# A change to a kernel

A Trainium2 kernel in raw Bass. Each change is traced through the code before it is run; then its result is given, and at the end why.

## The inputs

The reference program's inputs, by name, type and shape:

~~~text
x: float32 [8, 384, 32, 32]
L0_conv_qkvo_w: float32 [1536, 384, 1, 1]
L0_conv_qkvo_b: float32 [1536]
L0_conv_lepe_w: float32 [384, 1, 5, 5]
L0_conv_lepe_b: float32 [384]
L0_conv_proj_w: float32 [384, 384, 1, 1]
L0_conv_proj_b: float32 [384]
L1_conv_x_proj_weight: float32 [4, 44, 384]
L1_conv_dt_projs_weight: float32 [4, 384, 12]
L1_conv_dt_projs_bias: float32 [4, 384]
L1_conv_A_logs: float32 [1536, 16]
L1_conv_Ds: float32 [1536]
L1_conv_ln_weight: float32 [384]
L1_conv_ln_bias: float32 [384]
L2_conv_offset: float32 [48, 2]
L3_conv_wq: float32 [192, 384]
L3_conv_bq: float32 [192]
L3_conv_wk: float32 [192, 384]
L3_conv_bk: float32 [192]
L3_conv_wv: float32 [384, 384]
L3_conv_bv: float32 [384]
L3_conv_w_proj: float32 [384, 384]
L3_conv_b_proj: float32 [384]
L3_conv_bn_gamma: float32 [384]
L3_conv_bn_beta: float32 [384]
L3_conv_bn_mean: float32 [384]
L3_conv_bn_var: float32 [384]
L3_conv_w_se1: float32 [96, 384]
L3_conv_b_se1: float32 [96]
L3_conv_w_se2: float32 [384, 96]
L3_conv_b_se2: float32 [384]
~~~

## The kernel

This version passes the check below. Parts that the changes do not touch are left out, as marked.

~~~python
import numpy as np
import concourse.bass as bass
from concourse import mybir
from contextlib import ExitStack
F32 = mybir.dt.float32
ACT = mybir.ActivationFunctionType
ALU = mybir.AluOpType
AX = mybir.AxisListType
B, C, HH, WW = 8, 384, 32, 32
L = HH * WW
P = 128
NC = C // P
LB = L // P
HALF = 512
HEADS, HD = 12, 32
# ... lines 16 to 23 stand in the diff
SLOTS = 4
STEPS1 = K * NC * N
# ... lines 26 to 31 left out
SE = C // 4
# ... lines 33 to 35 left out
VEC = {n: i for i, n in enumerate(
    ["bq", "bk", "bv", "bo", "lepe_b", "proj_b", "D0", "D1", "D2", "D3", "ln_w", "ln_b",
     "dtb0", "dtb1", "dtb2", "dtb3", "bv3", "bproj3", "gamma", "beta", "mean", "var", "bse2"])}
NV = len(VEC)
DIRS = [(1, 0), (1, 1), (0, 0), (0, 1)]
# ... lines 41 to 48 stand in the diff
def slot_used(i):
    k, n = i // N, i % N
    return PER * k + NC * GN_ * (n // GN_) + (NC - 1) * GN_ + n % GN_
def scan_events(first, last):
# ... lines 53 to 60 left out
        for kind, lag, late in (("h", 1, 0.91), ("z", LAG, 0.92)):
# ... lines 62 to 77 left out
        for hf in range(2):
# ... lines 79 to 90 left out
        for kind, late in (("B", 1.0), ("C", 2.3)):
# ... lines 92 to 109 left out
def late_events():
    ev = [(0.5 + 1.6 * q, ("sh", q)) for q in range(6)]
# ... lines 112 to 126 left out
        at = 38.0 + u + (3.0 if u > 4 else 0.0)
# ... lines 128 to 130 left out
    for hf in range(2):
        for m in range(NC):
            at = 43.5 + 7.0 * hf + m
            ev += [(at, ("y3", NC * hf + m)), (at + 0.7, ("Y3", NC * hf + m))]
    ev += [(49.0, ("w3b",))] + [(53.3 + 0.7 * c, ("x3l", c)) for c in range(NC)]
    ev += [(54.1, ("p1",)), (54.5, ("p2",)), (55.1, ("p3",)), (55.5, ("p4",)), (56.1, ("p5",)), (56.3, ("p6",)),
# ... lines 137 to 142 stand in the diff
    ev += [(59.7 + 0.5 * i, ("qk", i)) for i in range(6)] + [(60.3 + 0.5 * i, ("Qk", i)) for i in range(6)]
# ... lines 144 to 169 stand in the diff
    ev += [(at + 3.3 + 0.5 * m, ("vo", m)) for m in range(NC)] + [(at + 3.9 + 0.5 * m, ("Vo", m)) for m in range(NC)]
    ev += [(at + 4.8, ("rg", 0)), (at + 5.0, ("rg", 1)), (at + 6.0, ("rg", 2))]
    ev += [(at + 6.1 + 0.5 * m, ("p0", m)) for m in range(NC)] + [(at + 6.7 + 0.5 * m, ("x1", m)) for m in range(NC)]
    ev += norm_events("scan", at + 8.0)
    return ev + [(at + 8.5 + 0.7 * c, ("x1s", c)) for c in range(NC)]
SCAN_KINDS = ("s", "a", "h", "z", "y", "m", "x", "d", "l", "t", "W", "K", "B", "C")
NORM_KINDS = ("ns", "nm", "nd", "nv", "ne", "nn")
# ... lines 177 to 190 stand in the diff
    return out
def is_late(ev):
    return ev[0] in LATE or (ev[0] in NORM_KINDS and ev[1] in ("blur", "attn3"))
# ... lines 194 to 200 stand in the diff
    seen = {("x", 0): 2, ("d", 0): 2 * NC if first else 2 * (NC - 1), ("x", 1): 0, ("d", 1): 0}
    out = []
    for ev in order:
        if ev[0] in "xd":
            out.append((side, None, None))
            side = None
# ... lines 207 to 211 left out
        elif ev == ("p2",) or (ev[0] in IN_BANK0 and ev[1] in IN_BANK0[ev[0]]):
            out.append((None, xs, ds))
            side, xs, ds = ev, None, None
        else:
# ... lines 216 to 233 stand in the diff
        ident = sb("ident", P)
        group_avg = sb("group_avg", NC * NC * P)
        vecs = sb("vecs", NV * NC)
        vec96 = sb("vec96", 5)
        lepe_w = sb("lepe_w", NC * 25)
# ... lines 239 to 258 left out
        K1 = 1024
        SIDE = 31 * K1
        R_ = sb("R", SIDE + 19840)
        ps = ctx.enter_context(nc.psum_tensor("ps", [P, 8, HALF], F32))
# ... lines 263 to 265 left out
        def side(at, words):
            return R_[:, SIDE + at:SIDE + at + words]
        def vec(name, c):
            i = VEC[name] * NC + c
            return vecs[:, i:i + 1]
        def banks(b):
            return ps[:, b:b + 2, :].rearrange("p b n -> p (b n)")
# ... lines 273 to 280 left out
        decay = [reg((21 + i) * K1, K1) for i in range(3)]
        state = [reg((24 + i) * K1, K1) for i in range(HELD)]
        xdbl = reg(30 * K1, K1)
        drive = banks(6)
        xa0 = chunks(side(3072, 3 * K1))
# ... lines 286 to 296 stand in the diff
        XA = chunks(side(15744, 3 * K1))
        XC = chunks(side(0, 3 * K1))
        ylast = blocks(side(3072, 3 * K1))
        gel = [side(6144 + c * K1, K1) for c in range(NC)]
        xn2 = chunks(side(3072, 3 * K1))
# ... lines 302 to 311 left out
        q3 = side(9216, 2 * K1).rearrange("p (c l) -> p c l", c=2)
# ... lines 313 to 321 left out
        nmx4, sums4, diff4 = (a[:, :].rearrange("p (r b f) -> p r b f", r=GH, b=LB) for a in (nmx, sums, diff))
# ... lines 323 to 370 left out
        s_ps = sem("scores_for_max", GROUPS0 * SB)
        s_max = sem("rowmax_ready", GROUPS0 * SB)
        s_sum = sem("half_sums_ready", GROUPS0 * SB)
        n_df = sem("max_differences_ready", GROUPS0)
        n_ex = sem("max_differences_exp", GROUPS0)
        n_l = sem("row_sums_ready", GROUPS0)
        n_ln = sem("row_logs_ready", GROUPS0)
        q2_in = sem("qk_moved", 16 * (4 + 8 * GROUPS0))
        mr_in = sem("maxrow_moved", 64 * GROUPS0)
# ... lines 380 to 391 stand in the diff
        vo_ps = sem("gate_projected", NC)
        vo_sb = sem("gate_evacuated", NC)
        r_sb = sem("gated_result_ready", NC)
        p0_ps = sem("proj0_in_psum", NC)
        x1 = sem("x1_ready", NC)
# ... lines 397 to 401 left out
        b_ld = [sem(f"b_row_loaded{i}", 16 * K * N // SLOTS) for i in range(SLOTS)]
        c_ld = [sem(f"c_row_loaded{i}", 16 * K * N // SLOTS) for i in range(SLOTS)]
# ... lines 404 to 462 left out
        block = ctx.enter_context(nc.Block())
        def img3(a, img):
            return a[img].rearrange("(c p) l -> p c l", p=P)
        def transposed(ap):
            return ap.rearrange("p (h w) -> p w h", w=WW)
# ... lines 468 to 474 stand in the diff
                              ("row_index", R_[:, 0:1]), ("col_row", R_[:, 32:64])]:
                sp.dma_start(dst, t[name]).then_inc(c_in.h, 16)
            with nc.allow_non_contiguous_dma(reason="48 offsets, once"):
                for q in range(4):
                    src = t["offset"][q * PG:(q + 1) * PG, :].rearrange("g d -> (g d)")
                    sp.dma_start(R_[32 * q:32 * q + 32, 64:64 + 2 * PG],
                                 src[None, :].to_broadcast([32, 2 * PG])).then_inc(c_in.h, 16)
                src = t["offset"].rearrange("g d -> (g d)")
                sp.dma_start(R_[:, 96:96 + 2 * POS], src[None, :].to_broadcast([P, 2 * POS])).then_inc(c_in.h, 16)
            def scan(img, kind, k, first=False):
                if kind == "W":
                    at = 64 * (k % 2)
                    sp.wait_ge(xd_sb.h, xd_sb.at(img, 2 * k + 2))
                    sp.dma_start(bc_d[k], xdbl[at:at + 2 * N, :]).then_inc(bc_st.h, 16)
                if kind == "K":
                    at = 64 * (k % 2) + 32
                    sp.wait_ge(bc_st.h, bc_st.at(img, 16 * (k + 1)))
                    sp.dma_start(w_dt[at:at + R, :], t["w_dt"][:, k * C:(k + 1) * C]).then_inc(wd_in.h, 16)
                if kind == "B":
# ... lines 494 to 496 left out
                    elif not first:
                        sp.wait_ge(b_sb.h, b_sb.at(img - 1, slot_used(i - SLOTS + K * N) + 1))
                    row = bc_d[i // N, i % N:i % N + 1, :]
                    sp.dma_start(rows_b[i % SLOTS], row.to_broadcast([P, L])).then_inc(b_ld[i % SLOTS].h, 16)
# ... lines 501 to 554 left out
            def early(img, kind, c=0, j=0, first=False):
# ... lines 556 to 563 left out
                if kind == "q2":
                    g = c
                    if g == 0:
                        sp.wait_ge(s_ps.h, s_ps.at(img, 1))
                        for pair in range(2):
# ... lines 569 to 578 stand in the diff
                    sp.wait_ge(n_row.h, n_row.at(img, g + 1))
                    for r in range(GH):
# ... lines 581 to 594 stand in the diff
                    sp.dma_start(img3(t["out"], img)[:, c, :], XA[:, c, :]).then_inc(x1_st.h, 16)
            for c in range(NC):
                early(0, "xa", c, first=None)
# ... lines 598 to 628 left out
        def _(pe):
            def group_mean(src, col):
                for m in range(NC):
                    near = [a for a in range(NC) if abs(a - m) < 2]
                    for a in near:
                        mm = pe.matmul(ps[:, 3, col + m:col + m + 1], ga[:, a, m, :], src[:, a:a + 1],
                                       start=a == near[0], stop=a == near[-1])
                return mm
            def project(dst, lhs, rhs, parts=P):
                for hf in range(2):
                    for c in range(NC):
                        mm = pe.matmul(dst[0:parts, hf * HALF:(hf + 1) * HALF], lhs[:, c], rhs(c, hf),
# ... lines 641 to 644 left out
            def turn_blocks(bank, src):
                for b in range(LB):
                    mm = pe.matmul(ps[:, bank + b // 4, (b % 4) * P:(b % 4 + 1) * P], src(b), ident[:, :],
                                   start=True, stop=True, is_transpose=True)
                return mm
# ... lines 650 to 654 left out
            def after_side(img, ev):
# ... lines 656 to 674 left out
                if kind == "vt":
                    pe.wait_ge(vt_sb.h, vt_sb.at(img + 1, n))
                if kind == "S":
# ... lines 678 to 683 stand in the diff
                    pe.wait_ge(vo_sb.h, vo_sb.at(img + 1, n))
                if kind == "p0":
                    pe.wait_ge(x1.h, x1.at(img + 1, n))
            def norm(img, kind, which):
                if which == "attn0" and kind == "nm":
                    pe.wait_ge(g0_stat.h, g0_stat.at(img, 1))
                    group_mean(gn0_t[:, 0:3], 0).then_inc(g0_mean.h, 1)
                if which == "attn0" and kind == "nv":
                    pe.wait_ge(g0_dev.h, g0_dev.at(img, 1))
                    group_mean(gn0_t[:, 16:19], 8).then_inc(g0_var.h, 1)
                if which == "scan" and kind == "nm":
                    pe.wait_ge(gu_stat.h, gu_stat.at(img, 1))
                    group_mean(gnu_t[:, 0:3], 0).then_inc(gu_mean.h, 1)
                if which == "scan" and kind == "nv":
                    pe.wait_ge(gu_dev.h, gu_dev.at(img, 1))
                    group_mean(gnu_t[:, 16:19], 8).then_inc(gu_var.h, 1)
                if which in ("blur", "attn3") and kind == "nm":
                    pe.wait_ge(gn_stat.h, gn_stat.at(img, 1 + (which == "attn3")))
                    group_mean(gn_t[:, 0:3], 0).then_inc(gn_mean.h, 1)
                if which in ("blur", "attn3") and kind == "nv":
                    pe.wait_ge(gn_dev.h, gn_dev.at(img, 1 + (which == "attn3")))
                    group_mean(gn_t[:, 16:19], 8).then_inc(gn_var.h, 1)
            def early(img, kind, a=0, j=0, scans=1, first=False):
# ... lines 707 to 710 left out
                if kind == "qk":
# ... lines 712 to 716 left out
                    project(banks(2 * (a % 2)), w0a[:, :, a * P:(a + 1) * P], rows_of(xa0)).then_inc(qk_ps.h, 1)
                if kind == "vt":
# ... lines 719 to 723 left out
                    for c in range(NC):
                        mm = pe.matmul(ps[:, b % 2, 0:C], xa0[:, c, b * P:(b + 1) * P], w0a[:, c, 2 * C:3 * C],
# ... lines 726 to 788 stand in the diff
                        pe.wait_ge(t_exp.h, t_exp.at(img, GROUPS0 * TB))
# ... lines 790 to 796 stand in the diff
                if kind == "p0":
# ... lines 798 to 800 left out
                    if m == 2:
                        pe.wait_ge(x1.h, x1.at(img, 1))
                    project(banks(2 * (m % 2)), wp0[:, :, m * P:(m + 1) * P], rows_of(heads)).then_inc(p0_ps.h, 1)
            wx = w_xproj[:, :].rearrange("p (c k r) -> p c k r", c=NC, k=K)
            def scan(img, kind, k, u=0, first=False):
# ... lines 806 to 809 left out
                if kind == "m":
                    c = u
                    pe.wait_ge(y_sb.h, y_sb.at(img, STEPS1 // 2 // GN_ - NC + c + 1))
                    turn_blocks(4, lambda b: ysum[:, b, c * P:(c + 1) * P]).then_inc(mg_ps.h, 1)
                    pe.wait_ge(mg_sb.h, mg_sb.at(img, c + 1))
                    turn_blocks(4, lambda b: turned[:, b * P:(b + 1) * P]).then_inc(mg_tp.h, 1)
                if kind == "x":
# ... lines 817 to 822 left out
                    for c in range(NC):
                        rhs = U[:, c, :]
                        rhs = transposed(rhs)[:, u * 16:u * 16 + 16, :] if cols else rhs[:, u * HALF:(u + 1) * HALF]
                        mm = pe.matmul(ps[0:XR, 0, :], wx[:, c, cols + 2 * back, :], rhs, start=c == 0, stop=c == NC - 1)
                    mm.then_inc(xd_ps.h, 1)
                if kind == "d":
                    c, hf = u // 2, u % 2
# ... lines 830 to 1000 left out
        def _(act):
            act.wait_ge(c_in.h, 16 * 14)
            act.activation(negA[:, :], negA[:, :], ACT.Exp).then_inc(pre_a.h, 1)
            act.wait_ge(pre_v.h, 1)
            for which, n in enumerate((PG, POS)):
                at = 1024 + which * 8192
                for lo, wide in [(at, n * 32)] + [(at + 2048 + 64 * j, n) for j in range(5)]:
                    act.activation(R_[:, lo:lo + wide], R_[:, lo:lo + wide], ACT.Exp, scale=-2.0).then_inc(pre_a.h, 1)
            act.wait_ge(pre_v.h, 3)
            def early(img, kind, a=0, j=0, scans=1, first=False):
                if kind == "Qk":
# ... lines 1012 to 1015 left out
                    if i < 3:
                        act.activation(q4[:, i, :], banks(2 * (i % 2)), ACT.Identity, bias=qb[:, i:i + 1], scale=SC0)\
                            .then_inc(qk_sb.h, 1)
                    else:
# ... lines 1020 to 1031 stand in the diff
                if kind == "N4":
# ... lines 1033 to 1062 stand in the diff
                    act.wait_ge(vo_ps.h, vo_ps.at(img, m + 1))
                    if m == 2:
                        act.wait_ge(r_sb.h, r_sb.at(img, 1))
                    act.activation(gate0[m % 2], banks(2 * (m % 2)), ACT.Identity, bias=vec("bo", m)).then_inc(vo_sb.h, 1)
            def scan(img, kind, k, u=0, first=False):
# ... lines 1068 to 1071 left out
                if kind == "x":
# ... lines 1073 to 1078 left out
                    act.activation(xdbl[at:at + XR, u * HALF:(u + 1) * HALF], ps[0:XR, 0, :], ACT.Copy).then_inc(xd_sb.h, 1)
                if kind == "d":
                    c, hf = u // 2, u % 2
# ... lines 1082 to 1085 left out
                    act.activation(dt[:, c, hf * HALF:(hf + 1) * HALF], ps[:, 0, :], ACT.Relu,
                                   bias=vec(f"dtb{cols + 2 * back}", c))
                    act.activation(part, ps[:, 0, :], ACT.Abs, bias=vec(f"dtb{cols + 2 * back}", c)).then_inc(dt_abs.h, 1)
                    act.drain()
                    act.activation(part, part, ACT.Exp, scale=-1.0)
                if kind == "l":
                    act.drain()
                    act.activation(dtu[:, u, :], dtu[:, u, :], ACT.Ln, bias=1.0).then_inc(dt_ln.h, 1)
# ... lines 1094 to 1114 left out
            def late(img, kind, u=0):
# ... lines 1116 to 1149 left out
                if kind == "Y3":
                    hf, m = u // NC, u % NC
                    act.wait_ge(y3_ps.h, y3_ps.at(img, u + 1))
                    act.activation(y3[:, m, hf * HALF:(hf + 1) * HALF], ps[:, 2 + m % 2, :], ACT.Identity,
                                   bias=vec("bv3", m), accum_out=se_t[:, u:u + 1]).then_inc(y3_sb.h, 1)
# ... lines 1155 to 1192 left out
        def _(pool):
# ... lines 1194 to 1197 left out
            def norm(img, which):
                if which == "attn0":
                    pool.wait_ge(g0_eps.h, g0_eps.at(img, 1))
                    pool.tensor_tensor(gn0_t[:, 32:35], gn0_t[:, 24:27], half_neg[:, 0:3], ALU.pow).then_inc(g0_rstd.h, 1)
                if which == "scan":
                    pool.wait_ge(gu_eps.h, gu_eps.at(img, 1))
                    pool.tensor_tensor(gnu_t[:, 32:35], gnu_t[:, 24:27], half_neg[:, 0:3], ALU.pow).then_inc(gu_rstd.h, 1)
# ... lines 1205 to 1210 stand in the diff
                    cols, back = DIRS[k]
                    pool.wait_ge(dt_sum.h, dt_sum.at(img, k * NC + c + 1))
# ... lines 1213 to 1216 left out
                    pool.tensor_tensor(d_out, d_in, u_in, ALU.mult).then_inc(dt_sb.h, 1)
                if kind == "h":
                    i, k, c, n = place(k)
                    slot = (k * N + n) % SLOTS
                    if c == 0:
                        pool.wait_ge(c_ld[slot].h, c_ld[slot].at(img, 16 * ((k * N + n) // SLOTS + 1)))
# ... lines 1223 to 1225 left out
                    pool.tensor_tensor(state[i % HELD], state[i % HELD], rows_c[slot], ALU.mult).then_inc(hc_sb.h, 1)
            def late(img, kind, u=0):
                if kind == "ln1":
                    pool.wait_ge(ln_st.h, ln_st.at(img, 1))
# ... lines 1230 to 1237 stand in the diff
            for ev in in_order(scan_events(True, False), early_events()):
                if ev[0] in "th":
# ... lines 1240 to 1251 stand in the diff
                if ev[0] in "th":
                    scan(B - 1 + ev[1], ev[0], *ev[2:])
                elif is_late(ev):
# ... lines 1255 to 1261 left out
        def _(v):
# ... lines 1263 to 1266 left out
            for which, (n, off) in enumerate(((PG, R_[:, 64:64 + 2 * PG].rearrange("p (g d) -> p g d", d=2)[:, :, 1]),
# ... lines 1268 to 1299 left out
                for j in range(5):
                    ins = v.tensor_tensor(taps[j], taps[j], taps[j], ALU.mult)
# ... lines 1302 to 1340 left out
            v.tensor_tensor(bvl, vec3("bv"), vec3("lepe_b"), ALU.add)
# ... lines 1342 to 1362 left out
            def normalize(dst, src, t):
                for c in range(NC):
                    ins = v.tensor_scalar(dst[:, c, :], src[:, c, :], t[:, 3 + c:4 + c], t[:, 32 + c:33 + c],
                                          ALU.subtract, ALU.mult)
                return ins
            def norm(img, kind, which):
                if which == "attn0":
                    if kind == "ns":
                        v.wait_ge(xa_in.h, xa_in.at(img, 16 * NC))
                        channel_stats(xa0, gn0_t).then_inc(g0_stat.h, 1)
                    if kind == "nd":
                        v.wait_ge(g0_mean.h, g0_mean.at(img, 1))
                        deviation(gn0_t).then_inc(g0_dev.h, 1)
                    if kind == "ne":
                        v.wait_ge(g0_var.h, g0_var.at(img, 1))
                        var_eps(gn0_t).then_inc(g0_eps.h, 1)
                    if kind == "nn":
                        v.wait_ge(g0_rstd.h, g0_rstd.at(img, 1))
                        normalize(xa0, xa0, gn0_t).then_inc(g0_out.h, 1)
                if which == "scan":
                    if kind == "ns":
                        v.drain()
                        channel_stats(XA, gnu_t).then_inc(gu_stat.h, 1)
                    if kind == "nd":
                        v.wait_ge(gu_mean.h, gu_mean.at(img, 1))
                        deviation(gnu_t).then_inc(gu_dev.h, 1)
                    if kind == "ne":
                        v.wait_ge(gu_var.h, gu_var.at(img, 1))
                        var_eps(gnu_t).then_inc(gu_eps.h, 1)
                    if kind == "nn":
                        v.wait_ge(gu_rstd.h, gu_rstd.at(img, 1))
                        normalize(U, XA, gnu_t).then_inc(gu_out.h, 1)
                if which in ("blur", "attn3"):
                    g = int(which == "attn3")
                    if kind == "ns":
                        v.drain()
                        channel_stats(XC, gn_t).then_inc(gn_stat.h, 1)
                    if kind == "nd":
                        v.wait_ge(gn_mean.h, gn_mean.at(img, g + 1))
                        deviation(gn_t).then_inc(gn_dev.h, 1)
                    if kind == "ne":
                        v.wait_ge(gn_var.h, gn_var.at(img, g + 1))
                        var_eps(gn_t).then_inc(gn_eps.h, 1)
                    if kind == "nn":
                        v.wait_ge(gn_rstd.h, gn_rstd.at(img, g + 1))
                        normalize((xn2, xn3)[g], XC, gn_t).then_inc(gn_out.h, 1)
# ... lines 1409 to 1411 left out
            def early(img, kind, a=0, j=0, scans=1):
                if kind in ("ns", "nd", "ne", "nn"):
                    norm(img, kind, a)
                if kind == "Vt":
                    v.wait_ge(vt_ps.h, vt_ps.at(img, a + 1))
                    v.tensor_copy(vT[:, a, :], ps[:, a % 2, 0:C]).then_inc(vt_sb.h, 1)
# ... lines 1418 to 1427 stand in the diff
                    v.drain()
                    v.tensor_tensor(diff4, nmax3[:, :, :, None].to_broadcast([P, GH, LB, 2]), nmx4, ALU.subtract)\
                        .then_inc(n_df.h, 1)
                if kind == "N3":
                    v.wait_ge(s_sum.h, s_sum.at(img, SB * (a + 1)))
# ... lines 1433 to 1435 left out
                    v.tensor_reduce(logs3, diff4, AX.X, ALU.add).then_inc(n_l.h, 1)
# ... lines 1437 to 1440 left out
                if kind == "M":
                    v.wait_ge(n_ps.h, n_ps.at(img, a + 1))
                    v.tensor_copy(nrow[:, :], ps[:, 0, 0:P]).then_inc(n_row.h, 1)
                if kind == "xn":
                    v.wait_ge(xb_in.h, xb_in.at(img, 16 * NC))
                    normalize(xn0, xn0, gn0_t).then_inc(g0_again.h, 1)
                if kind == "rg":
# ... lines 1448 to 1454 stand in the diff
                    m = a
                    if m == 0:
                        v.wait_ge(xr_in.h, xr_in.at(img, 16 * NC))
                    v.wait_ge(p0_ps.h, p0_ps.at(img, m + 1))
                    v.scalar_tensor_tensor(XA[:, m, :], banks(2 * (m % 2)), vec("proj_b", m), XA[:, m, :],
                                           ALU.add, ALU.add).then_inc(x1.h, 1)
            def scan(img, kind, k, u=0, first=False):
# ... lines 1462 to 1475 left out
                if kind == "s":
                    i, k, c, n = place(k)
                    slot = (k * N + n) % SLOTS
                    if c == 0:
                        v.wait_ge(b_ld[slot].h, b_ld[slot].at(img, 16 * ((k * N + n) // SLOTS + 1)))
# ... lines 1481 to 1652 left out
~~~

## The check

Each version is built for the chip and then run in the instruction-level simulator with its race detector on. The run must end, and the outputs must be finite and agree with the reference within bounds. A version can fail by a data race, a semaphore race, a deadlock, NaN or inf, wrong values, a read of memory that it has not written, or a refusal by the build. The simulator fills memory that was never written with NaN and refuses most reads of bytes that still belong to an earlier tile.

## Change 1, to the kernel above

~~~diff
--- before.py
+++ after.py
@@ -16,8 +16,9 @@
 SC0 = HD ** -0.5
 GH = 4
 GROUPS0 = HEADS // GH
-SB = 4 * LB
-TB = 2 * LB * (GH // 2)
+SB = 2 * LB * GH
+TB = 2 * LB * GH
+TAPS = 25
 K, R, N = 4, 12, 16
 XR = R + 2 * N
 GN_ = 4
@@ -41,8 +42,8 @@
 DIRS = [(1, 0), (1, 1), (0, 0), (0, 1)]
 PER = STEPS1 // K
 AHEAD = 1.25
-S_STEPS, N_STEPS, T_STEPS = 9, 3, 20
-DIAGS = 8
+S_FIRST, S_STEPS, T_STEPS, T_LAST = 12.0, 25.0, 28.0, 22.0
+DIAGS = 4
 def place(i):
     k, u = i // PER, i % PER
     return i, k, u // GN_ % NC, GN_ * (u // (NC * GN_)) + u % GN_
@@ -137,6 +138,18 @@
            (57.1, ("p7",))]
     ev += [(57.5 + 0.5 * m, ("f", m)) for m in range(NC)] + [(58.1 + 0.5 * m, ("fx", m)) for m in range(NC)]
     return ev + [(58.9 + 0.7 * c, ("out", c)) for c in range(NC)]
+def first_pass(g, at, steps, late_max, late_sum):
+    ev = []
+    for n in range(SB):
+        t = at + n * steps / SB
+        ev += [(t, ("S", SB * g + n)), (t + late_max, ("R", SB * g + n)), (t + late_sum, ("P", SB * g + n))]
+    ev += [(at + 3.0, ("q2", g))] + ([(at + 3.5, ("k2", 0))] if g == 0 else [])
+    at += steps + 0.4
+    return ev + [(at, ("N1", g)), (at + 0.02, ("N2", g)), (at + 0.7, ("N3", g)), (at + 0.72, ("N4", g)), (at + 1.4, ("N5", g)),
+                 (at + 1.45, ("N", g)), (at + 2.0, ("M", g)), (at + 2.1, ("mr", g)), (at + 2.15, ("tv", g)),
+                 (at + (2.2 if g == 0 else 3.0), ("pv", g))]
+def second_bank(a):
+    return 2 if a < (GROUPS0 - 1) * TB else (2, 0, 1)[a % TB % 3]
 def early_events():
     ev = [(53.0 + 0.6 * c, ("xa", c)) for c in range(NC)] + [(55.0 + 0.8 * j, ("w0", j)) for j in range(3)]
     ev += norm_events("attn0", 55.0)
@@ -144,26 +157,28 @@
     ev += [(62.6 + 0.3 * b, ("vt", b)) for b in range(LB)] + [(63.2 + 0.3 * b, ("Vt", b)) for b in range(LB)]
     ev += [(65.9, ("vz",))]
     at = 66.0
+    ev += first_pass(0, at, S_FIRST, 0.15, 0.32)
+    at += S_FIRST + 2.8
     for g in range(GROUPS0):
-        for n in range(SB):
-            t = at + n * S_STEPS / SB
-            ev += [(t, ("S", SB * g + n)), (t + 0.30, ("R", SB * g + n)), (t + 0.32, ("P", SB * g + n))]
-        ev += [(at + (3.0 if g == 0 else 0.3), ("q2", g))]
-        at += S_STEPS + 0.1
-        ev += [(at, ("N1", g)), (at + 0.02, ("N2", g)), (at + 0.7, ("N3", g)), (at + 0.72, ("N4", g)), (at + 1.5, ("N5", g)),
-               (at + 1.55, ("N", g)), (at + 2.0, ("M", g)), (at + 2.1, ("mr", g))]
-        ev += [(at + 0.3, ("tv", g)), (at + 0.4, ("pv", g))]
-        at += N_STEPS - 0.1
-        apart = T_STEPS / TB
+        last = g == GROUPS0 - 1
+        steps = T_LAST if last else T_STEPS
+        if not last:
+            ev += first_pass(g + 1, at + 0.4, S_STEPS, 0.35, 0.60)
+        apart = steps / TB
         for j in range(TB):
             t = at + apart * j
-            ev += [(t, ("T", TB * g + j)), (t + 0.02, ("E", TB * g + j))]
-            if j % 2:
-                ev += [(t + apart + 0.01, ("V", (TB * g + j) // 2))]
-        ev += [(at + 0.5 + 0.7 * j, ("dg", g, j)) for j in range(25)]
-        ev += [(at + 4 * apart + 0.7 * j + 0.3, ("dw", g, j)) for j in range(25)]
-        ev += [(at + T_STEPS + apart + 0.2, ("O", g))]
-        at += T_STEPS + 1
+            ev += [(t, ("T", TB * g + j)), (t + (1.0 if last else 0.5) * apart + 0.005, ("E", TB * g + j))]
+            if j % GH == GH - 1:
+                ev += [(t + 2.2 * apart, ("V", (TB * g + j) // GH))]
+        half = steps / 2
+        for hf in range(2):
+            for j in range(TAPS):
+                t = at + half * hf + 6.4 * apart + (half - 5 * apart) * j / TAPS
+                ev += [(t - 1.6, ("dg", g, TAPS * hf + j)), (t, ("dw", g, TAPS * hf + j))]
+            ev += [(at + half * (hf + 1) + 1.8 * apart, ("O", 2 * g + hf))]
+        at += steps + 0.2
+        ev += [(at, ("k2", g + 1))] if not last else []
+        at += 1.2
     ev += [(at - 0.3 + 0.5 * c, ("xb", c)) for c in range(NC)] + [(at + 1.1, ("wg",))]
     ev += [(at + 2.9 + 0.5 * c, ("xr", c)) for c in range(NC)]
     ev += [(at + 3.1, ("xn",))]
@@ -177,14 +192,16 @@
 EARLY = frozenset(e[0] for _, e in early_events() if e[0] not in NORM_KINDS)
 LATE = frozenset(e[0] for _, e in late_events() if e[0] not in NORM_KINDS)
 def in_order(*groups):
+    readers = {"S": "P", "T": "E", "tv": "pv", "N": "M", "qk": "Qk", "vt": "Vt", "vo": "Vo", "p0": "x1", "lt": "gl", "m2": "M2",
+               "q3": "Q3", "v3": "V3", "s3": "e3", "f": "fx", "p2": "p3"}
     out, reader, put_off = [], None, []
     for _, ev in sorted((pe for g in groups for pe in g), key=lambda pe: pe[0]):
         if ev[0] in "xd" and reader is not None:
             put_off.append(ev)
             continue
         out.append(ev)
-        if ev[0] == "T" or (ev[0] == "S" and ev[1] % 2 == 0):
-            reader = ("E" if ev[0] == "T" else "P", ev[1])
+        if ev == ("p2",) or (ev[0] in IN_BANK0 and ev[1] in IN_BANK0[ev[0]]):
+            reader = (readers[ev[0]], *ev[1:])
         if ev == reader:
             out += put_off
             reader, put_off = None, []
@@ -194,7 +211,8 @@
 def is_early(ev):
     return ev[0] in EARLY or (ev[0] in NORM_KINDS and ev[1] in ("attn0", "scan"))
 IN_BANK0 = {"lt": (0, 2), "m2": (0, 2, 4), "q3": (0, 2), "v3": range(0, LB, 2), "s3": range(LB), "f": (0, 2),
-            "qk": (0, 2, 4), "vt": range(0, LB, 2), "S": range(0, GROUPS0 * SB, 2), "N": range(GROUPS0), "T": range(GROUPS0 * TB),
+            "qk": (0, 2, 4), "vt": range(0, LB, 2), "S": range(0, GROUPS0 * SB, 2), "N": range(GROUPS0), "tv": range(GROUPS0),
+            "T": [a for a in range(GROUPS0 * TB) if second_bank(a) == 0],
             "vo": (0, 2), "p0": (0, 2)}
 def bank0_users(order, first):
     side, xs, ds = None, None, None if first else (0, 2 * (NC - 1))
@@ -216,18 +234,18 @@
             out.append((None, None, None))
     return out
 class Signal:
-    def __init__(self, handle, per):
-        self.h, self.per = handle, per
+    def __init__(self, handle, per, first):
+        self.h, self.per, self.first = handle, per, first
     def at(self, img, n):
-        return img * self.per + (n + 1)
+        return img * self.per + (n + self.first)
 def build(nc, t):
     ctx = ExitStack()
     with ctx:
         def sb(name, cols, parts=P):
             return ctx.enter_context(nc.sbuf_tensor(name, [parts, cols], F32))
         signals = []
-        def sem(name, per):
-            s = Signal(ctx.enter_context(nc.semaphore(name)), per)
+        def sem(name, per, first=1):
+            s = Signal(ctx.enter_context(nc.semaphore(name)), per, first)
             if per:
                 signals.append(s)
             return s
@@ -286,11 +304,11 @@
         w0a = chunks(side(12288, NC * 3 * C))
         k4, q4, vT = chunks(side(0, 3 * K1)), chunks(side(6144, 3 * K1)), blocks(side(15744, 3 * K1))
         heads = chunks(side(9216, 3 * K1))
-        pT = [side(at, K1).rearrange("p (j q) -> p j q", j=2) for at in (3072, 4096, 5120, 12288)]
-        q2 = [[side(at, K1) for at in pair] for pair in ((10240, 11264), (6144, 11264), (6144, 7168))]
+        pT = [side(at + HALF * j, HALF) for at in (3072, 4096, 5120, 12288) for j in range(2)]
+        q2 = [[side(at, K1) for at in pair] for pair in ((10240, 11264), (0, 6144), (1024, 7168))]
         k2 = [side(13312, K1), side(18816, K1)]
         vpad = side(14336, 36 * 36)
-        diag = [[side(6144 + K1 * g + P * i, P) for i in range(DIAGS)] for g in range(GROUPS0)]
+        diag = [[side(9216 + K1 * g + HALF + P * i, P) for i in range(DIAGS)] for g in range(GROUPS0)]
         xn0 = chunks(side(6144, 3 * K1))
         wo0, wp0 = chunks(side(3072, NC * C)), chunks(side(3072 + NC * C, NC * C))
         gate0 = [side(12288, K1), side(13312, K1)]
@@ -380,12 +398,12 @@
         n_sb = sem("negmax_ready", GROUPS0)
         n_ps = sem("negmax_turned", GROUPS0)
         n_row = sem("maxrow_ready", GROUPS0)
-        t_ps = sem("scoresT_ready", GROUPS0 * TB)
-        t_exp = sem("probsT_ready", GROUPS0 * TB)
-        pv_ps = sem("products_done", GROUPS0 * TB // 2)
-        dg_sb = sem("tap_diagonal_ready", 25 * GROUPS0)
-        dg_ps = sem("tap_summed", 25 * GROUPS0)
-        o_sb = sem("heads_ready", GROUPS0)
+        t_ps = sem("scoresT_ready", GROUPS0 * TB, 401)
+        t_exp = sem("probsT_ready", GROUPS0 * TB, 401)
+        pv_ps = sem("products_done", GROUPS0 * TB // GH)
+        dg_sb = sem("tap_diagonal_ready", 2 * TAPS * GROUPS0)
+        dg_ps = sem("tap_summed", 2 * TAPS * GROUPS0)
+        o_sb = sem("heads_ready", 2 * GROUPS0)
         vz_sb = sem("padding_zeroed", 1)
         lv_ps = sem("v_transposed", NC)
         lv_sb = sem("v_padded", NC)
@@ -468,7 +486,7 @@
         @block.sync
         def _(sp):
             for s in signals:
-                sp.sem_inc(s.h, 1)
+                sp.sem_inc(s.h, s.first)
             for name, dst in [("ident", ident[:, :]), ("group_avg", group_avg[:, :]), ("vecs", vecs[:, :]),
                               ("vec96", vec96[0:QC3, :]), ("lepe_w", lepe_w[:, :]), ("A_logs", negA[:, :]),
                               ("w_xproj", w_xproj[:, :]),
@@ -569,10 +587,16 @@
                             for row in (HD, HD + 64):
                                 sp.dma_start(k2[pair][row:row + 1, :], ones[0:LB, :]).then_inc(q2_in.h, 16)
                     else:
-                        sp.wait_ge(pv_ps.h, pv_ps.at(img, 2 * LB * g))
+                        sp.wait_ge(t_ps.h, t_ps.at(img, TB * (g - 1) + 1))
                     for r in range(GH):
                         rows = slice(64 * (r % 2), 64 * (r % 2) + HD)
                         sp.dma_start(q2[g][r // 2][rows, :], q4[HD * r:HD * r + HD, g, :]).then_inc(q2_in.h, 16)
+                if kind == "k2":
+                    g = c
+                    if g:
+                        sp.wait_ge(t_ps.h, t_ps.at(img, TB * g))
+                    for r in range(GH):
+                        rows = slice(64 * (r % 2), 64 * (r % 2) + HD)
                         sp.dma_start(k2[r // 2][rows, :], k4[HD * r:HD * r + HD, g, :]).then_inc(q2_in.h, 16)
                 if kind == "mr":
                     g = c
@@ -581,14 +605,14 @@
                         row = 64 * (r % 2) + HD
                         sp.dma_start(q2[g][r // 2][row:row + 1, :], nrow[HD * r:HD * r + LB, :]).then_inc(mr_in.h, 16)
                 if kind == "xb":
-                    sp.wait_ge(pv_ps.h, pv_ps.at(img, GROUPS0 * TB // 2))
+                    sp.wait_ge(pv_ps.h, pv_ps.at(img, GROUPS0 * TB // GH))
                     sp.dma_start(xn0[:, c, :], img3(t["x"], img)[:, c, :]).then_inc(xb_in.h, 16)
                 if kind == "wg":
-                    sp.wait_ge(pv_ps.h, pv_ps.at(img, GROUPS0 * TB // 2))
+                    sp.wait_ge(pv_ps.h, pv_ps.at(img, GROUPS0 * TB // GH))
                     sp.dma_start(wo0, t["w_qkvo"][:, :, 3 * C:4 * C]).then_inc(wb_in.h, 16)
                     sp.dma_start(wp0, t["w_proj0"]).then_inc(wb_in.h, 16)
                 if kind == "xr":
-                    sp.wait_ge(pv_ps.h, pv_ps.at(img, GROUPS0 * TB // 2))
+                    sp.wait_ge(pv_ps.h, pv_ps.at(img, GROUPS0 * TB // GH))
                     sp.dma_start(XA[:, c, :], img3(t["x"], img)[:, c, :]).then_inc(xr_in.h, 16)
                 if kind == "x1s":
                     sp.wait_ge(x1.h, x1.at(img, c + 1))
@@ -678,6 +702,8 @@
                     pe.wait_ge(s_sum.h, s_sum.at(img + 1, n))
                 if kind == "N":
                     pe.wait_ge(n_row.h, n_row.at(img + 1, n))
+                if kind == "tv":
+                    pe.wait_ge(lv_sb.h, lv_sb.at(img + 1, n))
                 if kind == "T":
                     pe.wait_ge(t_exp.h, t_exp.at(img + 1, n))
                 if kind == "vo":
@@ -726,63 +752,60 @@
                                        start=c == 0, stop=c == NC - 1)
                     mm.then_inc(vt_ps.h, 1)
                 if kind == "S":
-                    g, qc, hf, pair = a // SB, a % SB // 4, a % 4 // 2, a % 2
+                    g, qc, hf, r = a // SB, a % SB // 8, a % 8 // 4, a % 4
                     if a == 0:
                         pe.wait_ge(qk_sb.h, qk_sb.at(img, 6))
                         pe.wait_ge(vt_sb.h, vt_sb.at(img, LB))
-                    if a >= 2:
+                    if a % SB >= 2:
                         pe.wait_ge(s_sum.h, s_sum.at(img, a - 1))
-                    if a % SB == 0 and g:
-                        pe.wait_ge(t_exp.h, t_exp.at(img, TB * g))
-                    if a % SB == 1 and g:
-                        pe.wait_ge(o_sb.h, o_sb.at(img, g))
-                    for r in (2 * pair, 2 * pair + 1):
-                        mm = pe.matmul(ps[:, r, :], q4[HD * r:HD * r + HD, g, qc * P:(qc + 1) * P],
-                                       k4[HD * r:HD * r + HD, g, hf * HALF:(hf + 1) * HALF], start=True, stop=True)
-                    mm.then_inc(s_ps.h, 1)
+                    elif g:
+                        pe.wait_ge(lv_sb.h, lv_sb.at(img, g))
+                    pe.matmul(ps[:, a % 2, :], q4[HD * r:HD * r + HD, g, qc * P:(qc + 1) * P],
+                              k4[HD * r:HD * r + HD, g, hf * HALF:(hf + 1) * HALF], start=True, stop=True).then_inc(s_ps.h, 1)
                 if kind == "N":
                     pe.wait_ge(n_sb.h, n_sb.at(img, a + 1))
                     pe.matmul(ps[:, 0, 0:P], negm[:, :], ident[:, :], start=True, stop=True, is_transpose=True)\
                         .then_inc(n_ps.h, 1)
                 if kind == "T":
-                    g, kb, qh, pair = a // TB, a % TB // 4, a % 4 // 2, a % 2
-                    bank = 0 if scans else 4 * (a % 2)
-                    if a % TB == 0:
+                    g, qh, kb, r, n = a // TB, a % TB // 32, a % 32 // 4, a % 4, a % TB
+                    if n == 0:
                         pe.wait_ge(n_row.h, n_row.at(img, g + 1))
                         pe.wait_ge(q2_in.h, q2_in.at(img, 16 * (4 + 8 * (g + 1))))
                         pe.wait_ge(mr_in.h, mr_in.at(img, 64 * (g + 1)))
-                    if scans and a:
+                    if second_bank(a) == 2 and g < GROUPS0 - 1:
+                        if a:
+                            pe.wait_ge(t_exp.h, t_exp.at(img, a))
+                    elif n == 0:
                         pe.wait_ge(t_exp.h, t_exp.at(img, a))
-                    if not scans and a >= 2:
-                        pe.wait_ge(t_exp.h, t_exp.at(img, a - 1))
-                    for j in range(2):
-                        rows = slice(64 * j, 64 * j + HD + 1)
-                        mm = pe.matmul(ps[:, bank + j, :], k2[pair][rows, kb * P:(kb + 1) * P],
-                                       q2[g][pair][rows, qh * HALF:(qh + 1) * HALF], start=True, stop=True)
-                    mm.then_inc(t_ps.h, 1)
+                    elif n < 3:
+                        pe.wait_ge(lv_sb.h, lv_sb.at(img, NC))
+                    else:
+                        pe.wait_ge(t_exp.h, t_exp.at(img, a - 2))
+                    rows = slice(64 * (r % 2), 64 * (r % 2) + HD + 1)
+                    pe.matmul(ps[:, second_bank(a), :], k2[r // 2][rows, kb * P:(kb + 1) * P],
+                              q2[g][r // 2][rows, qh * HALF:(qh + 1) * HALF], start=True, stop=True).then_inc(t_ps.h, 1)
                 if kind == "V":
-                    g, kb, qh = a // (2 * LB), a % (2 * LB) // 2, a % 2
-                    if kb == 0 and qh == 0:
-                        pe.wait_ge(lv_sb.h, lv_sb.at(img, g + 1))
-                    pe.wait_ge(t_exp.h, t_exp.at(img, 2 * a + 2))
+                    g, qh, kb = a // (2 * LB), a // LB % 2, a % LB
+                    if kb == 0 and a:
+                        pe.wait_ge(o_sb.h, o_sb.at(img, a // LB))
+                    pe.wait_ge(t_exp.h, t_exp.at(img, GH * a + GH))
                     for r in range(GH):
-                        mm = pe.matmul(ps[HD * r:HD * r + HD, 2 + qh, :], vT[:, kb, P * g + HD * r:P * g + HD * r + HD],
-                                       pT[(2 * a + r // 2) % 4][:, r % 2, :], start=kb == 0, stop=kb == LB - 1,
-                                       skip_group_check=True)
+                        mm = pe.matmul(ps[HD * r:HD * r + HD, 3, :], vT[:, kb, P * g + HD * r:P * g + HD * r + HD],
+                                       pT[(GH * a + r) % 8], start=kb == 0, stop=kb == LB - 1, skip_group_check=True)
                     mm.then_inc(pv_ps.h, 1)
                 if kind == "dw":
-                    m = a
+                    m, hf, tap = a, j // TAPS, j % TAPS
                     vp = vpad.rearrange("p (h w) -> p h w", w=36)
-                    pe.wait_ge(dg_sb.h, dg_sb.at(img, 25 * m + j + 1))
-                    for hf in range(2):
-                        win = vp[:, j // 5 + 16 * hf:j // 5 + 16 * hf + 16, j % 5:j % 5 + WW]
-                        mm = pe.matmul(ps[:, 2 + hf, :], diag[m][j % DIAGS], win, start=False, stop=False,
-                                       skip_group_check=True)
-                    mm.then_inc(dg_ps.h, 1)
+                    if j == 0:
+                        pe.wait_ge(lv_sb.h, lv_sb.at(img, m + 1))
+                    pe.wait_ge(dg_sb.h, dg_sb.at(img, 2 * TAPS * m + j + 1))
+                    win = vp[:, tap // 5 + 16 * hf:tap // 5 + 16 * hf + 16, tap % 5:tap % 5 + WW]
+                    pe.matmul(ps[:, 3, :], diag[m][j % DIAGS], win, start=False, stop=False, skip_group_check=True)\
+                        .then_inc(dg_ps.h, 1)
                 if kind == "tv":
                     m = a
-                    pe.wait_ge(s_sum.h, s_sum.at(img, SB * (m + 1)))
-                    turn_blocks(2, lambda b: vT[:, b, m * P:(m + 1) * P]).then_inc(lv_ps.h, 1)
+                    pe.wait_ge(n_row.h, n_row.at(img, m + 1))
+                    turn_blocks(0, lambda b: vT[:, b, m * P:(m + 1) * P]).then_inc(lv_ps.h, 1)
                 if kind == "vo":
                     m = a
                     if m == 0:
@@ -790,7 +813,7 @@
                         pe.wait_ge(g0_again.h, g0_again.at(img, 1))
                         pe.wait_ge(wb_in.h, wb_in.at(img, 32))
                     if m == 1:
-                        pe.wait_ge(o_sb.h, o_sb.at(img, NC))
+                        pe.wait_ge(o_sb.h, o_sb.at(img, 2 * NC))
                     if m == 2:
                         pe.wait_ge(vo_sb.h, vo_sb.at(img, 1))
                     project(banks(2 * (m % 2)), wo0[:, :, m * P:(m + 1) * P], rows_of(xn0)).then_inc(vo_ps.h, 1)
@@ -1020,12 +1043,10 @@
                         act.activation(k4[:, i - 3, :], banks(2 * (i % 2)), ACT.Identity, bias=vec("bk", i - 3))\
                             .then_inc(qk_sb.h, 1)
                 if kind == "P":
-                    g, qc, hf, pair = a // SB, a % SB // 4, a % 4 // 2, a % 2
+                    qc, hf, r = a % SB // 8, a % 8 // 4, a % 4
                     act.wait_ge(s_max.h, s_max.at(img, a + 1))
-                    for r in (2 * pair, 2 * pair + 1):
-                        ins = act.activation(ps[:, r, :], ps[:, r, :], ACT.Exp, bias=nmx4[:, r, qc, hf:hf + 1],
-                                             accum_out=sums4[:, r, qc, hf:hf + 1])
-                    ins.then_inc(s_sum.h, 1)
+                    act.activation(ps[:, a % 2, :], ps[:, a % 2, :], ACT.Exp, bias=nmx4[:, r, qc, hf:hf + 1],
+                                   accum_out=sums4[:, r, qc, hf:hf + 1]).then_inc(s_sum.h, 1)
                 if kind == "N2":
                     act.wait_ge(n_df.h, n_df.at(img, a + 1))
                     act.activation(diff[:, :], diff[:, :], ACT.Exp).then_inc(n_ex.h, 1)
@@ -1033,30 +1054,22 @@
                     act.wait_ge(n_l.h, n_l.at(img, a + 1))
                     act.activation(logs[:, :], logs[:, :], ACT.Ln).then_inc(n_ln.h, 1)
                 if kind == "O":
-                    act.wait_ge(pv_ps.h, pv_ps.at(img, 2 * LB * (a + 1)))
-                    act.activation(heads[:, a, :], banks(2), ACT.Copy).then_inc(o_sb.h, 1)
-                if kind == "dg":
-                    m = a
-                    if j == 0:
-                        act.wait_ge(q2_in.h, q2_in.at(img, 16 * (4 + 8 * (m + 1))))
-                    if j >= DIAGS:
-                        act.wait_ge(dg_ps.h, dg_ps.at(img, 25 * m + j - DIAGS + 1))
-                    act.activation(diag[m][j % DIAGS], ident[:, :], ACT.Copy, scale=lepe_w[:, m * 25 + j:m * 25 + j + 1])\
-                        .then_inc(dg_sb.h, 1)
+                    g, qh = a // 2, a % 2
+                    act.wait_ge(pv_ps.h, pv_ps.at(img, LB * (a + 1)))
+                    act.activation(heads[:, g, qh * HALF:(qh + 1) * HALF], ps[:, 3, :], ACT.Copy).then_inc(o_sb.h, 1)
                 if kind == "E":
-                    bank = 0 if scans else 4 * (a % 2)
                     act.wait_ge(t_ps.h, t_ps.at(img, a + 1))
-                    if a >= 4:
-                        act.wait_ge(pv_ps.h, pv_ps.at(img, (a - 4) // 2 + 1))
-                    act.activation(pT[a % 4].rearrange("p j q -> p (j q)"), banks(bank), ACT.Exp).then_inc(t_exp.h, 1)
+                    if a >= 8:
+                        act.wait_ge(pv_ps.h, pv_ps.at(img, (a - 8) // GH + 1))
+                    act.activation(pT[a % 8], ps[:, second_bank(a), :], ACT.Exp).then_inc(t_exp.h, 1)
                 if kind == "pv":
                     m = a
                     act.wait_ge(lv_ps.h, lv_ps.at(img, m + 1))
                     act.wait_ge(vz_sb.h, vz_sb.at(img, 1))
                     if m:
-                        act.wait_ge(dg_ps.h, dg_ps.at(img, 25 * m))
+                        act.wait_ge(dg_ps.h, dg_ps.at(img, 2 * TAPS * m))
                     inner = vpad.rearrange("p (h w) -> p h w", w=36)[:, 2:34, 2:34]
-                    act.activation(inner, banks(2).rearrange("p (h w) -> p h w", w=WW), ACT.Identity, bias=vec("bv", m))\
+                    act.activation(inner, banks(0).rearrange("p (h w) -> p h w", w=WW), ACT.Identity, bias=vec("bv", m))\
                         .then_inc(lv_sb.h, 1)
                 if kind == "Vo":
                     m = a
@@ -1205,6 +1218,14 @@
                 if which in ("blur", "attn3"):
                     pool.wait_ge(gn_eps.h, gn_eps.at(img, 1 + (which == "attn3")))
                     pool.tensor_tensor(gn_t[:, 32:35], gn_t[:, 24:27], half_neg[:, 0:3], ALU.pow).then_inc(gn_rstd.h, 1)
+            def diagonal(img, m, j):
+                if j >= DIAGS:
+                    pool.wait_ge(dg_ps.h, dg_ps.at(img, 2 * TAPS * m + j - DIAGS + 1))
+                elif j == 0:
+                    pool.wait_ge(t_ps.h, t_ps.at(img, TB * m + 1))
+                tap = m * TAPS + j % TAPS
+                pool.tensor_tensor(diag[m][j % DIAGS], ident[:, :], lepe_w[:, tap:tap + 1].to_broadcast([P, P]), ALU.mult)\
+                    .then_inc(dg_sb.h, 1)
             def scan(img, kind, k, u=0, next_drive=True):
                 if kind == "t":
                     c = u
@@ -1230,8 +1251,11 @@
                     pool.tensor_tensor(ln_t[:, 16:24], ln_t[:, 24:32], half_neg[:, 0:8], ALU.pow).then_inc(ln_r.h, 1)
                 if kind == "ne":
                     norm(img, u)
-            norm(0, "attn0")
-            norm(0, "scan")
+            for ev in in_order(early_events()):
+                if ev[0] == "ne":
+                    norm(0, ev[1])
+                if ev[0] == "dg":
+                    diagonal(0, *ev[1:])
             for ev in in_order(first_scan_events()):
                 if ev[0] == "t":
                     scan(0, ev[0], *ev[2:])
@@ -1240,12 +1264,16 @@
                     scan(ev[1], ev[0], *ev[2:])
                 elif ev[0] == "ne":
                     norm(1, ev[1])
+                elif ev[0] == "dg":
+                    diagonal(1, *ev[1:])
             with pool.Fori(1, B - 1) as img:
                 for ev in in_order(scan_events(False, False), late_events(), early_events()):
                     if ev[0] in "th":
                         scan(img + ev[1], ev[0], *ev[2:])
                     elif is_early(ev) and ev[0] == "ne":
                         norm(img + 1, ev[1])
+                    elif ev[0] == "dg":
+                        diagonal(img + 1, *ev[1:])
                     elif is_late(ev):
                         late(img - 1, *ev[0:2])
             for ev in in_order(scan_events(False, True), late_events()):
@@ -1418,10 +1446,9 @@
                 if kind == "vz":
                     v.memset(vpad, 0.0).then_inc(vz_sb.h, 1)
                 if kind == "R":
-                    qc, hf, pair = a % SB // 4, a % 4 // 2, a % 2
+                    qc, hf, r = a % SB // 8, a % 8 // 4, a % 4
                     v.wait_ge(s_ps.h, s_ps.at(img, a + 1))
-                    v.tensor_reduce(nmx4[:, 2 * pair:2 * pair + 2, qc, hf], ps[:, 2 * pair:2 * pair + 2, :], AX.X, ALU.max,
-                                    negate=True).then_inc(s_max.h, 1)
+                    v.tensor_reduce(nmx4[:, r, qc, hf:hf + 1], ps[:, a % 2, :], AX.X, ALU.max, negate=True).then_inc(s_max.h, 1)
                 if kind == "N1":
                     v.wait_ge(s_max.h, s_max.at(img, SB * (a + 1)))
                     v.tensor_reduce(nmax3, nmx4, AX.X, ALU.min)
@@ -1448,7 +1475,7 @@
                     m = a
                     v.drain()
                     v.wait_ge(vo_sb.h, vo_sb.at(img, m + 1))
-                    v.wait_ge(o_sb.h, o_sb.at(img, m + 1))
+                    v.wait_ge(o_sb.h, o_sb.at(img, 2 * m + 2))
                     v.scalar_tensor_tensor(heads[:, m, :], heads[:, m, :], bvl[:, m:m + 1], gate0[m % 2], ALU.add, ALU.mult)\
                         .then_inc(r_sb.h, 1)
                 if kind == "x1":
~~~

### Trace

1. The diff in order.
- Constants: `SB = TB = 64`, `TAPS = 25`, `DIAGS = 4`.
- Events: `first_pass` runs the scores of group g+1 under the T pass of group g. `second_bank` puts T in bank 2, and in the last group in banks 2, 0, 1. `dw` is split by half, and there is a new event `k2`.
- `in_order` gets a `readers` table; `IN_BANK0` gains `tv` and only the T steps in bank 0.
- `Signal` gets `first`; `t_ps` and `t_exp` start at 401.
- SBUF: `pT` becomes 8 slots of 512 words; `q2[1]`, `q2[2]` and `diag` move.
- Counts: `pv_ps` 48, `dg_sb`/`dg_ps` 150, `o_sb` 6.
- SP, PE, Activation, Pool and Vector bodies follow. The diagonals move from Activation to Pool.

2. Semaphore origin. `sp.sem_inc(s.h, s.first)` adds 401 to `t_ps` and `t_exp`, and `at` adds the same `self.first`. For image 0, n=1 the target is 402, reached by the first increment. At the end of image 7 it is 401+8*192=1937. Every printed wait on both goes through `.at`, so the offset cancels. The Trainium skill does not give a limit on one increment.

3. S, R, P in banks 0 and 1. S(0) and S(1) wait `qk_sb` 6 and `vt_sb` 8. S(2) waits `s_sum` 1, which is P(0), the last user of bank 0. S(63) waits 62, so P(61). S(64) and S(65) wait `lv_sb` 1, so pv(0) has read banks 0 and 1. S(128) waits `lv_sb` 2. Does R overwrite statistics still in use? R(64) follows N1 and N3 of group 0 in the Vector queue, and S(64) itself follows pv(0), tv(0) and `n_row` 1, hence the whole N chain. P(64) cannot change `sums` before R(64). Clean.

4. N and tv. tv(m) writes banks 0 and 1 after `n_row` m+1. M has read bank 0 by then, and the N chain needed `s_sum` 64(m+1), so every P is over in bank 1. Readers in both banks are covered.

5. T and E banks. Groups 0 and 1: T(a) waits `t_exp` a, so bank 2 was read by E(a-1). T(0) relies on `qk_sb` 6, waited by S(0). Last group: n=0 waits `t_exp` 128; n=1 and 2 wait `lv_sb` 3, so pv(2) has left banks 0 and 1, and P(191) came before it; n=3 waits `t_exp` a-2, that is E(a-3), same bank. n=63 likewise. The skill's PSUM collision rule (two engines on one bank and quadrant) is met, since each reuse waits for its reader.

6. The probability ring. E(8) waits `pv_ps` 1, V(0), which read slots 0 to 3. E(12) waits 2. E(191) waits (183//4)+1=46, V(45), which read 180..183, slot 183%8=7=191%8. V(a) waits `t_exp` 4a+4. Can this cycle? V(n) is listed 2.2 steps after T(4n+3), before T(4n+6), and E(4n+8) is the first that needs it. No cycle.

7. Bank 3, V with taps. With T_STEPS 28, a step is 0.4375. V(0) is at 2.28, the first tap at 2.80, tap 24 at 14.14, V(7) at 14.53, O(0) at 14.79, V(8) at 16.28, tap 25 at 16.80. V(8) waits `o_sb` 1. In the last group a step is 0.344: V(32) 1.79, first tap 2.20, tap 24 at 11.11, V(39) 11.41, O(4) 11.62, V(40) 12.79, tap 25 at 13.2. `start=kb == 0` thus precedes all taps of its half. It sets bits on all four quadrants and 512 columns, so taps with `start=False` add. The skill has matmuls complete in program order, so O's wait on the final V covers the taps.

8. `q2` moved over `k4` and `q4`. q2(1) writes words 0..1023 and 6144..7167, that is `k4[:,0]` and `q4[:,0]`. It waits `t_ps` 1. T(0) waited `q2_in` 16*12, so the four ones rows, q2(0) and k2(0) have landed, and all S of group 0 precede it. q2(2) writes `k4[:,1]` and `q4[:,1]` after T(64), which waited 16*20, and S(127) is earlier in PE order. mr(1) and mr(2) follow `n_row` 2 and 3, whose S steps stand behind T(0) and T(64). Could the counts 12 and 20 be filled by later transfers? q2(1) needs T(0), q2(2) needs T(64): no.

9. `k2` reload. k2(1) waits `t_ps` 64, all readers of the old rows. k2(0) has no wait of its own but follows q2(0) on SP (3.0 before 3.5), which waited S(0), and S(0) follows the last read of `w0a`. `nrow`: M(1) follows N(1), which follows T(0) and so `mr_in` 64. Holds.

10. `diag[g]` occupies the second half of `heads[:, g]`: 9728, 10752, 11776. diag[1] overlaps `q2[0][0]` and diag[2] overlaps `q2[0][1]`; `diagonal` with j=0 waits T(64m), after every T of group 0. O(2g+1) overwrites diag[g] only after V(16g+15), behind tap 49. O(2g) writes the other half. Slot j%4 is guarded by `dg_ps` 50m+j-3, which is tap j-4.

11. Does the Pool wait close a loop? In groups 0 and 1 taps are 0.472 apart, so tap j-4 is listed 1.89 before tap j, ahead of dg(j) at 1.6. In the last group they are 0.371 apart: 1.485, so dg(j) is listed 0.115 before tap j-4 on which it waits. Tap j-4 needs only dg(j-4), already issued. A cycle needs a Pool `h` in that 0.115 window and, before that tap, a PE step needing it. `h` has lag 1 at 0.91 and `z` lag `LAG` at 0.92. If `LAG` were 1 this could bite; its value is on an unprinted line. A larger lag clears it.

12. `vpad`. pv(1) is at 28.8 after group 0 starts and waits `dg_ps` 50, whose tap is at 28.14 on PE. `lv_ps` comes from tv(1) at 27.95. The next T starts at 29.4. tap(1,0) waits `lv_sb` 2. Order consistent.

13. Deferral of x and d. `tv` is followed by `pv`, T in bank 0 by its E 1.015 steps later, the next such T three steps later. `vt`(2) and `Vt`(0) both fall near 63.2, so the reader may be replaced and x/d deferred until about 65.0, not lost, since Vt(6) closes it. Whether a scan event falls there is on omitted lines. `after_side` has its new `tv` wait on `lv_sb`.

14. Pool image coverage: image 0 runs `in_order(early_events())`, then image 1 beside the first scans, then `img + 1`. PE consumes taps for the same images. The multiply is SBUF to SBUF, legal on Pool; `lepe_w` has 75 columns and `tap` ends at 74.

15. Final accesses. xb, wg and xr wait `pv_ps` 48, so all V, all E and all T are over; vo(1) waits `o_sb` 6; rg waits 2m+2. `wb_in` gives vo(0) banks 0 and 1 free.

16. Weighing: no printed line leaves an access open. The riskiest new access is q2(1) written over `k4[:,0]`, closed by `t_ps.at(img, TB * (g - 1) + 1)` with T(0)'s `q2_in` wait. Residual risk is a deadlock from event order, by the unseen lag or the x/d deferral. The forecast is a pass.

Verdict before the run: it passes the check (chance of passing: 79 in 100).

### Result

The version passed the check. It also gave the right result on a Trainium2 chip.

## Why change 1 passed

A near version failed with a data race:

~~~text
PsumBankConflict: PSUM bank conflict (core 0): Activation READ(ps) and the earlier PE WRITE(ps) both use PSUM bank 3, partitions 0-31, and nothing orders them: the earlier instruction is PE instruction #275 and engine Activation is only synchronized with PE instructions through #274.
Prior Instruction I-2139 :  PE Matmult wait:S[tap_diagonal_ready]>=26 out=[dt.float32@ps_set+1536:[[4096, 128], [1, 512]]] in=[dt.float32@R_set+46228:[[51584, 128], [36, 16], [1, 32]], dt.float32@R_set+41472:[[51584, 128], [1, 128]]] start_tensor_calc=False stop_tensor_calc=False tile_size=(128, 128) tile_position=(0, 0)  update:S[tap_summed]++1
[cut]
~~~

From that version to this one:

~~~diff
--- before.py
+++ after.py
@@ -174,5 +174,5 @@
         for hf in range(2):
             for j in range(TAPS):
-                t = at + half * hf + 6.4 * apart + (half - 4 * apart) * j / TAPS
+                t = at + half * hf + 6.4 * apart + (half - 5 * apart) * j / TAPS
                 ev += [(t - 1.6, ("dg", g, TAPS * hf + j)), (t, ("dw", g, TAPS * hf + j))]
             ev += [(at + half * (hf + 1) + 1.8 * apart, ("O", 2 * g + hf))]
@@ -193,4 +193,6 @@
 LATE = frozenset(e[0] for _, e in late_events() if e[0] not in NORM_KINDS)
 def in_order(*groups):
+    readers = {"S": "P", "T": "E", "tv": "pv", "N": "M", "qk": "Qk", "vt": "Vt", "vo": "Vo", "p0": "x1", "lt": "gl", "m2": "M2",
+               "q3": "Q3", "v3": "V3", "s3": "e3", "f": "fx", "p2": "p3"}
     out, reader, put_off = [], None, []
     for _, ev in sorted((pe for g in groups for pe in g), key=lambda pe: pe[0]):
@@ -199,6 +201,6 @@
             continue
         out.append(ev)
-        if (ev[0] == "T" and second_bank(ev[1]) == 0) or (ev[0] == "S" and ev[1] % 2 == 0):
-            reader = ("E" if ev[0] == "T" else "P", ev[1])
+        if ev == ("p2",) or (ev[0] in IN_BANK0 and ev[1] in IN_BANK0[ev[0]]):
+            reader = (readers[ev[0]], *ev[1:])
         if ev == reader:
             out += put_off
~~~

The weakest place is PSUM bank 3, where V products and `dw` taps add up and Activation event O reads. O waits only for products: `act.wait_ge(pv_ps.h, pv_ps.at(img, LB * (a + 1)))`. It never waits for `dg_ps`. It is safe only if every tap of the half is issued on PE before that half's last V, because PE matmuls complete in program order (skill page).

`(half - 5 * apart) * j / TAPS` keeps that order. With `T_STEPS` 28, `apart` is 0.4375: tap 24 falls at 14.14 and V(7) at 14.525. In the last group the values are 11.11 and about 11.41.

With `4 * apart`, tap 24 falls at 14.56, after V(7). In the last group it would be 11.44, also late. The message fits: `tap_diagonal_ready` >=26 is, with the origin of 1, the wait of j=24 in image 0. That tap is PE #275, while Activation is synchronized only through #274, which is then V(7). The message does not print the Activation instruction; it is likely O(0), reading bank 3. The rule that two engines must not touch one bank and quadrant at once is on a skill page, and the message reports that conflict.

The trace in hindsight. Step 7 decided it: it listed tap 24 at 14.14 before V(7) at 14.53, and 11.11 before 11.41, and saw that O's wait on the last V covers the taps only through PE order. Step 11 left a possible cycle through the unprinted `LAG`, and step 13 left x and d deferral on omitted lines; the simulator run and the correct chip result settle that neither stopped this version. Step 14's claim that PE consumes taps for the same images also rested on left-out lines.

To carry over. When matmuls from two event streams add into one PSUM bank and the reader waits on only one stream, compute for every group length that the other stream's last matmul is issued before the awaited one.
